# A change to a kernel

A Trainium2 kernel in raw Bass. Each change is traced through the code before it is run; then its result is given, and at the end why.

## The inputs

The reference program's inputs, by name, type and shape:

~~~text
x: float32 [128, 128, 128]
adj: float32 [128, 128, 128]
L0_gnn_epsilon: float32 []
L0_gnn_W1: float32 [128, 512]
L0_gnn_b1: float32 [512]
L0_gnn_rms_weight: float32 [512]
L0_gnn_W2: float32 [512, 128]
L0_gnn_b2: float32 [128]
L0_ffn_W_gat: float32 [128, 16]
L0_ffn_att_src: float32 [4, 4]
L0_ffn_att_dst: float32 [4, 4]
L0_ffn_b_gat: float32 [16]
L0_ffn_ln_gamma: float32 [16]
L0_ffn_ln_beta: float32 [16]
L0_ffn_W1: float32 [4, 128, 256]
L0_ffn_b1: float32 [4, 256]
L0_ffn_W2: float32 [4, 256, 128]
L0_ffn_b2: float32 [4, 128]
L0_ffn_edge_index: int32 [2, 524288]
L1_gnn_W: float32 [128, 128]
L1_gnn_a: float32 [256, 1]
L1_ffn_gate_w: float32 [128, 8]
L1_ffn_gate_b: float32 [8]
L1_ffn_W1: float32 [8, 128, 256]
L1_ffn_b1: float32 [8, 256]
L1_ffn_W2: float32 [8, 256, 128]
L1_ffn_b2: float32 [8, 128]
~~~

## The kernel

This version passes the check below. Parts that the changes do not touch are left out, as marked.

~~~python
from contextlib import ExitStack
import concourse.bass as bass
from concourse import mybir
F32 = mybir.dt.float32
U32 = mybir.dt.uint32
I32 = mybir.dt.int32
U16 = mybir.dt.uint16
BF16 = mybir.dt.bfloat16
ALU = mybir.AluOpType
ACT = mybir.ActivationFunctionType
AX = mybir.AxisListType
P = 128
# ... lines 13 to 19 left out
HC = HEADS * CH
ROW = HC + HEADS
TAB = HC + 2 * HEADS
GC = 9
GROUP = GC * P
RING = 4
PARTS = 3
class Scope:
# ... lines 28 to 33 left out
    def sb(self, name, shape, dt=F32):
        return self.ctx.enter_context(self.nc.sbuf_tensor(f"{self.tag}_{name}", shape, dt))
    def bank(self, name):
        return self.ctx.enter_context(self.nc.psum_tensor(f"{self.tag}_{name}", [P, 512], F32))
    def sem(self, name):
        return self.ctx.enter_context(self.nc.semaphore(f"{self.tag}_{name}"))
    def block(self):
        return self.ctx.enter_context(self.nc.Block())
class Done:
    def __init__(self, eng, sem):
        self.eng, self.sem, self.base, self.n = eng, sem, 0, 0
    def link(self, ins):
        self.n += 1
        ins.then_inc(self.sem, 1)
        self.eng.wait_ge(self.sem, self.base + self.n)
    def mark(self, ins):
        self.n += 1
        ins.then_inc(self.sem, 1)
    def wait(self):
        self.eng.wait_ge(self.sem, self.base + self.n)
# ... lines 54 to 62 left out
class Sorter:
    def __init__(self, v, own, bufs):
        self.me, self.v, self.bufs = Done(v, own), v, bufs
    def exchange(self, pos, lo, n, d, first=False, directed=False):
        v, me = self.v, self.me
        src, dst = self.bufs[pos][:, lo:lo + n], self.bufs[1 - pos][:, lo:lo + n]
        if directed:
            s = src.rearrange("p (a q t d) -> p a q t d", q=2, t=2, d=d)
            o = dst.rearrange("p (a q t d) -> p a q t d", q=2, t=2, d=d)
            for q in range(2):
                plain, negated = s[:, :, q, q, :], s[:, :, q, 1 - q, :]
                me.mark(v.scalar_tensor_tensor(out=o[:, :, q, 0, :], in0=negated, scalar=-1.0, in1=plain,
# ... lines 75 to 77 left out
                if q == 0:
                    me.mark(last)
# ... lines 80 to 82 left out
        if first:
            me.mark(v.scalar_tensor_tensor(out=o[:, :, 0, :], in0=s[:, :, 1, :], scalar=-1.0, in1=s[:, :, 0, :],
# ... lines 85 to 87 left out
        me.mark(v.tensor_tensor(o[:, :, 0, :], s[:, :, 0, :], s[:, :, 1, :], ALU.min))
        return v.tensor_tensor(o[:, :, 1, :], s[:, :, 0, :], s[:, :, 1, :], ALU.max)
def sort_edges(nc, edge_index, sorted_src, sorted_dst, tables, nodes):
# ... lines 91 to 97 left out
    with Scope(nc, "sort") as s:
# ... lines 99 to 108 left out
        ident = s.sb("ident", [P, P])
# ... lines 110 to 132 left out
        banks = [s.bank(f"bank{k}") for k in range(8)]
# ... lines 134 to 138 left out
        turned = s.sem("turned")
# ... lines 140 to 183 left out
        def _(pool):
            pool.memset(no_src[:, :], 0).then_inc(consts, 1)
            pool.memset(no_dst[:, :], 2 * CLASS).then_inc(consts, 1)
            pool.memset(ident[:, :], 0.0).then_inc(consts, 1)
            pool.memset(ones[:, :], 1.0).then_inc(consts, 1)
            pool.memset(sum_to_last[:, :], 0.0).then_inc(consts, 1)
            pool.iota(iota_p[:, :], [[0, 1]], base=0, channel_multiplier=1,
                      allow_small_or_imprecise_dtypes=True).then_inc(consts, 1)
            pool.iota(odd[:, :], [[0, 1]], base=0, channel_multiplier=1).then_inc(consts, 1)
            pool.iota(block_no[:, :], [[0, P]], base=0, channel_multiplier=1,
                      allow_small_or_imprecise_dtypes=True).then_inc(consts, 1)
            pool.iota(bound_row[:, :], [[P, 2 * blocks]], base=0, channel_multiplier=0,
                      allow_small_or_imprecise_dtypes=True).then_inc(consts, 1)
            pool.iota(bound_col[:, :], [[CLASS, 2]], base=0, channel_multiplier=P,
                      allow_small_or_imprecise_dtypes=True).then_inc(consts, 1)
            pool.iota(iota_g[:, :], [[1, gmax]], base=0, channel_multiplier=0,
                      allow_small_or_imprecise_dtypes=True).then_inc(consts, 1)
            pool.wait_ge(consts, 11)
            pool.affine_select(out=first_to_last[:, :], in_=ident[:, :], compare_op=ALU.not_equal, fill=1.0,
                               base=P - 1, pattern=[[-1, P]], channel_multiplier=1).then_inc(consts, 1)
            pool.affine_select(out=shift_up[:, :], in_=ident[:, :], compare_op=ALU.not_equal, fill=1.0,
                               base=-1, pattern=[[-1, P]], channel_multiplier=1).then_inc(consts, 1)
            pool.affine_select(out=upto[:, :], in_=ones[:, :], compare_op=ALU.is_ge, fill=0.0,
                               base=0, pattern=[[1, P]], channel_multiplier=-1).then_inc(consts, 1)
            pool.memset(sum_to_last[:, P - 1:P], 1.0).then_inc(consts, 1)
            pool.wait_ge(consts, 15)
            pool.affine_select(out=ident[:, :], in_=ident[:, :], compare_op=ALU.not_equal, fill=1.0,
                               base=0, pattern=[[-1, P]], channel_multiplier=1).then_inc(consts, 1)
        @block.tensor
        def _(pe):
            pe.wait_ge(consts, 16)
            for t in range(turns):
                keys = bufs[holds[t]]
                for h in range(2):
                    pe.wait_ge(half_ready, 2 * t + h + 1)
                    for q in range(4):
                        for c in range(4):
                            at = P * (16 * h + 4 * q + c)
                            mm = pe.transpose(banks[4 * h + q][:, P * c:P * c + P], keys[:, at:at + P], ident[:, :])
                        mm.then_inc(pe_turned, 1)
            pe.wait_ge(below_ready, 1)
            pe.matmul(banks[0][:, 0:2 * blocks], ones[:, :], below[:, :], start=True, stop=True)
            for u in range(2):
                mm = pe.matmul(banks[1][:, u:u + 1], below[:, P * u:P * u + P], ones[:, 0:1], start=True, stop=True)
            mm.then_inc(rows_summed, 1)
# ... lines 229 to 254 left out
        def _(act):
            n = 0
            for t in range(turns):
                keys = bufs[1 - holds[t]]
                for h in range(2):
                    for q in range(4):
                        n += 1
                        at = 512 * (4 * h + q)
                        act.wait_ge(pe_turned, n)
                        act.activation(keys[:, at:at + 512], banks[4 * h + q][:, :], ACT.Copy).then_inc(turned, 1)
        @block.vector
        def _(v):
# ... lines 267 to 271 left out
            me.mark(v.tensor_scalar(cls[:, :], src[:, :], float(nodes - 1), float(CLASS), ALU.is_equal, ALU.mult))
            me.mark(v.tensor_scalar(bufs[0][:, :], dst[:, :], float(nodes), float(2 * CLASS), ALU.is_ge, ALU.mult))
            me.mark(v.tensor_single_scalar(odd[:, :], odd[:, :], 1, ALU.bitwise_and))
            me.wait()
            me.mark(v.tensor_scalar(sign[:, 0:1], odd[:, :], -2.0, 1.0, ALU.mult, ALU.add))
            me.mark(v.tensor_scalar(sign[:, 1:2], odd[:, :], 2.0, -1.0, ALU.mult, ALU.add))
# ... lines 278 to 284 left out
            for t in range(2):
                me.mark(v.tensor_scalar(keys[:, :, t], made[:, :, t], sign[:, t:t + 1], None, ALU.mult))
# ... lines 287 to 295 left out
            def stages(pos, h, distances, directed=False, first=False):
                for n, d in enumerate(distances):
                    ins = sorter.exchange(pos, h * half, half, d, first=first and n == 0,
                                          directed=directed and n == 0)
                    pos ^= 1
                    if n < len(distances) - 1:
                        me.link(ins)
                return pos, ins
            for h in range(2):
                after, ins = stages(pos, h, [1 << j for j in reversed(range(row_bits - 1))])
                ins.then_inc(half_ready, 1)
            pos = after
            assert pos == holds[0]
            t = 0
            for k in levels:
                for h in range(2):
                    v.wait_ge(turned, 8 * t + 4 * h + 4)
                    after, ins = stages(1 - holds[t], h, [1 << j for j in reversed(range(k - row_bits))],
                                        directed=k < bits, first=True)
                    me.link(ins)
                pos = after
                me.link(sorter.exchange(pos, 0, cols, half))
                pos ^= 1
                for h in range(2):
                    after, ins = stages(pos, h, [P << j for j in reversed(range(4))])
                    ins.then_inc(half_ready, 1)
                t += 1
                assert after == holds[t]
                for h in range(2):
                    v.wait_ge(turned, 8 * t + 4 * h + 4)
                    after, ins = stages(1 - holds[t], h, [1 << j for j in reversed(range(7))])
                    ins.then_inc(half_ready, 1)
                t += 1
                assert after == holds[t]
            v.wait_ge(half_ready, 2 * turns + 2)
            ints = bufs[1 - final][:, :].bitcast(I32)
            me.mark(v.tensor_single_scalar(ints, bufs[final][:, :].bitcast(I32), LOW_BITS, ALU.logical_shift_right))
# ... lines 333 to 339 left out
            me.mark(v.tensor_scalar(bufs[1 - final][:, :], cls[:, :], float(2 * CLASS), 0.0, ALU.is_lt, ALU.add,
                                    accum_out=valid[:, :]))
            v.wait_ge(rows_summed, 1)
            v.tensor_scalar(row_of[:, :], banks[0][:, 0:2 * blocks], iota_p[:, 0:1], None, ALU.is_equal)\
                .then_inc(row_ready, 1)
            me.mark(v.tensor_copy(before_n[:, :], banks[1][:, 0:2]))
# ... lines 346 to 359 left out
            for u in range(2):
                ins = v.tensor_scalar(begin_diag[:, u, :], ident[:, :], begin[:, u:u + 1], None, ALU.mult)
                if u == 0:
                    me.mark(ins)
            ins.then_inc(diag_ready, 1)
# ... lines 365 to 368 left out
            for u in range(2):
                ins = v.tensor_scalar(offset[:, u, :], spans[:, :], end[:, u:u + 1], 0.0, ALU.is_lt, ALU.add,
                                      accum_out=n_win[:, u:u + 1])
                if u == 0:
                    me.mark(ins)
            ins.then_inc(n_ready, 1)
            v.wait_ge(first_done, 1)
            me.mark(v.memset(tables["first"][:, :, blocks:], n_edges))
            me.mark(v.tensor_copy(tables["first"][:, :, 0:blocks],
                                  banks[3][:, 0:2 * blocks].rearrange("p (u b) -> p u b", u=2)))
            v.wait_ge(n_summed, 1)
            me.mark(v.tensor_copy(upto_n[:, :], banks[1][:, 0:2]))
            me.mark(v.tensor_reduce(end[:, 0:1], banks[2][:, 0:2], AX.X, ALU.max))
            me.wait()
            me.mark(v.tensor_tensor(before_n[:, :], upto_n[:, :], n_win[:, :], ALU.subtract))
            me.mark(v.tensor_scalar(tables["count"][:, :], end[:, 0:1], 1.0, None, ALU.max))
# ... lines 385 to 388 left out
            for u in range(2):
                me.mark(v.tensor_scalar(offset[:, u, :], iota_g[:, :], upto_n[:, u:u + 1], None, ALU.is_lt))
# ... lines 391 to 396 left out
            for u in range(2):
                v.wait_ge(tables_done, u + 1)
                me.mark(v.tensor_scalar(tables["more"][:, u, :], banks[4 + 2 * u][:, 0:gmax], float(n_edges), None,
                                        ALU.add))
                me.mark(v.tensor_copy(tables["block"][:, u, :], banks[5 + 2 * u][:, 0:gmax]))
# ... lines 402 to 407 left out
        me.link(v.scalar_tensor_tensor(out=work, in0=work, scalar=-0.5, in1=x, op0=ALU.mult, op1=ALU.mult))
        me.link(v.scalar_tensor_tensor(out=y, in0=work, scalar=1.5, in1=y, op0=ALU.add, op1=ALU.mult))
def norm_rows(v, me, turn, src, stats, mv, rstd, out):
    v.sem_inc(turn, 1)
    for j in range(TB):
        me.mark(v.bn_stats(stats[:, j, :], src[j]))
    me.wait()
    v.sem_inc(turn, 1)
    for j in range(TB):
        me.mark(v.bn_aggr(mv[:, j, 0:2], stats[:, j, :]))
# ... lines 418 to 420 left out
    for j in range(TB):
        ins = v.tensor_scalar(out[:, j, :], src[j], mv[:, j, 0:1], rstd[:, j:j + 1], ALU.subtract, ALU.mult)
    return ins
def gin_layer(nc, x, adj, w, keep):
    tiles = x.shape[0]
# ... lines 426 to 429 left out
    with Scope(nc, "gin") as s:
        ident = s.sb("ident", [P, P])
# ... lines 432 to 452 left out
        b_h = [s.bank(f"b_h{k}") for k in range(TB)]
        b_ht = [s.bank(f"b_ht{k}") for k in range(2)]
        b_adj = b_agg = b_xt = s.bank("b_turn")
        b_o = b_p = s.bank("b_o")
# ... lines 457 to 485 left out
        def _(sp):
# ... lines 487 to 491 left out
            def load(t0, k):
                sp.dma_start(adj_sb[:, k, :, :], av[:, bass.ds(t0, TB), :]).then_inc(arrived[k], 16)
                sp.dma_start(x_keep[:, bass.ds(t0, TB), :], xv[:, bass.ds(t0, TB), :]).then_inc(arrived[k], 16)
            for k in range(2):
                load(k * TB, k)
            with sp.Fori(0, groups // 2 - 1) as i:
# ... lines 498 to 501 left out
        def _(pool):
            pool.memset(ident[:, :], 0.0).then_inc(consts, 1)
            pool.wait_ge(consts, 1)
            pool.affine_select(out=ident[:, :], in_=ident[:, :], compare_op=ALU.not_equal, fill=1.0,
                               base=0, pattern=[[-1, P]], channel_multiplier=1).then_inc(consts, 1)
        @block.tensor
        def _(pe):
            pe.wait_ge(weights, 16 * 7)
            pe.wait_ge(consts, 2)
            with pe.Fori(0, groups // 2) as i:
                for k in range(2):
                    g = 2 * i + k
                    pe.wait_ge(arrived[k], 32 * i + 32)
                    for j in range(TB):
                        mm = pe.transpose(b_adj[:, P * j:P * j + P], adj_sb[:, k, j, :], ident[:, :])
                    mm.then_inc(adj_turned, 1)
                    pe.wait_ge(adj_ready, g + 1)
                    pe.wait_ge(xn_ready, g + 1)
                    for j in range(TB):
                        mm = pe.matmul(b_agg[:, P * j:P * j + P], xn[:, j, :], adj_t[:, j, :],
                                       start=True, stop=True)
                    mm.then_inc(agg_done, 1)
# ... lines 524 to 526 left out
                    def turn_hidden(j):
# ... lines 528 to 530 left out
                        for c in range(HK):
                            mm = pe.transpose(b_ht[j % 2][:, P * c:P * c + P], hb[:, j, P * c:P * c + P],
                                              ident[:, :])
                        mm.then_inc(h_turned, 1)
                    turn_hidden(0)
                    for j in range(TB):
# ... lines 537 to 539 left out
                        for c in range(HK):
                            mm = pe.matmul(b_o[:, P * j:P * j + P], ht[:, j % 2, P * c:P * c + P], w2[:, c, :],
                                           start=(c == 0), stop=(c == HK - 1))
                        mm.then_inc(out_done, 1)
                    pe.wait_ge(norm_ready, g + 1)
                    for j in range(TB):
                        mm = pe.transpose(b_xt[:, P * j:P * j + P], xn[:, j, :], ident[:, :])
                    mm.then_inc(x_turned, 1)
                    pe.wait_ge(xt_kept, g + 1)
                    for j in range(TB):
                        mm = pe.matmul(b_p[:, HC * j:HC * j + HC], xt[:, j, :], wg[:, :], start=True, stop=True)
                    mm.then_inc(proj_done, 1)
        @block.scalar
        def _(act):
            act.wait_ge(weights, 16 * 7)
            with act.Fori(0, groups) as g:
                act.wait_ge(agg_done, g + 1)
                act.activation(flat(agg_t[:, :, :]), b_agg[:, :], ACT.Copy).then_inc(agg_ready, 1)
# ... lines 558 to 565 left out
                act.activation(flat(xt[:, :, :]), b_xt[:, :], ACT.Copy).then_inc(xt_ready, 1)
                act.activation(flat(xt_keep[:, bass.ds(g * TB, TB), :]), b_xt[:, :], ACT.Copy).then_inc(xt_kept, 1)
        @block.vector
        def _(v):
# ... lines 570 to 573 left out
            with v.Fori(0, groups // 2) as i:
                for k in range(2):
                    g = 2 * i + k
                    me.base, me.n = per * g, 0
                    src = x_keep[:, bass.ds(g * TB, TB), :]
# ... lines 579 to 581 left out
                    v.scalar_tensor_tensor(
                        out=adj_t[:, :, :], in0=over(ident[:, :].unsqueeze(1), [P, TB, P]),
# ... lines 584 to 605 left out
                    v.tensor_copy(proj_keep[:, bass.ds(g * TB, TB), 0:HC],
                                  b_p[:, 0:TB * HC].rearrange("p (a b) -> p a b", a=TB)).then_inc(proj_kept, 1)
                    n = me.n
            assert n == per, n
def edge_attention(nc, w, sorted_src, sorted_dst, tables, table, keep):
    tiles = keep["x"].shape[1]
# ... lines 612 to 616 left out
    E = CH
    LOOK = PARTS * HEADS
    SUM = PARTS * ROW
    with Scope(nc, "att") as s:
        ident = s.sb("ident", [P, P])
        iota_b = s.sb("iota_b", [P, P], BF16)
        node_no = s.sb("node_no", [P, 2, tiles + RING])
        base_no = s.sb("base_no", [P, tiles + RING])
# ... lines 625 to 628 left out
        beta = s.sb("beta", [P, HC])
        self_e = s.sb("self_e", [P, tiles, HEADS])
        hub_e = s.sb("hub_e", [P, tiles, HEADS])
        far = s.sb("far", [P, tiles, HEADS])
        rest = hub_e
        far_parts = s.sb("far_parts", [P, tiles + 1, PARTS, HEADS], BF16)
        hub_row = s.sb("hub_row", [P, TAB])
        hub = s.sb("hub", [P, tiles + RING])
        more_hub = s.sb("more_hub", [P, tiles])
        work = s.sb("work", [P, tiles, 2])
        small = s.sb("small", [P, tiles])
        small2 = s.sb("small2", [P, tiles])
        rs = s.sb("rs", [P, tiles])
        top = s.sb("top", [P, HEADS])
        top_sb = s.sb("top_sb", [P, HEADS])
        idx = s.sb("idx", [P, RING, GC], I32)
# ... lines 645 to 650 stand in the diff
        got = s.sb("got", [P, RING, GC, TAB])
        oh = s.sb("oh", [P, 2, GC, P], BF16)
        oht = s.sb("oht", [P, 2, GC, P], BF16)
        look = s.sb("look", [P, GC, HEADS])
        msg = s.sb("msg", [P, GC, ROW])
        left = s.sb("left", [P, GC, ROW])
        parts = s.sb("parts", [P, 2, GC, PARTS, ROW], BF16)
        added = s.sb("added", [P, ROW])
        more_count = s.sb("more_count", [P, 1])
        space = [a[:, :, :, :].rearrange("p k c n -> p (k c n)").bitcast(F32) for a in (oh, oht)]
        scores, *pick = [a.rearrange("p (t f) -> p t f", f=E) for a in
# ... lines 662 to 669 stand in the diff
        top_all = s.sem("top_all")
        shifted = s.sem("shifted")
        exps_done = s.sem("exps_done")
        table_out = s.sem("table_out")
        hub_in = s.sem("hub_in")
        more_in = s.sem("more_in")
# ... lines 676 to 681 stand in the diff
        more_free = s.sem("more_free")
        rows_in = [s.sem(f"rows_in{k}") for k in range(RING)]
        wide_in = [s.sem(f"wide_in{k}") for k in range(2)]
        gathered = [s.sem(f"gathered{k}") for k in range(RING)]
        turn = s.sem("turn")
        turn_s = s.sem("turn_s")
# ... lines 688 to 693 stand in the diff
        sum_done = s.sem("sum_done")
        diff_ready = s.sem("diff_ready")
        diff_exp = s.sem("diff_exp")
        block = s.block()
        rounds = tiles // RING
        def rows_at(array, at):
            return array[bass.ds(at, GROUP), :].rearrange("(p c) o -> p (c o)", p=P)
        def wide_at(at):
            return sorted_dst[bass.ds(at, GROUP), :].rearrange("n o -> o n").broadcast_to([P, GROUP])
        def count_of(eng):
            return eng.value_load(tables["count"][0:1, 0:1], min_val=1, max_val=gmax)
        @block.sync
        def _(sp):
            for dst, src, n in ((att_src, "att_src", HC), (att_dst, "att_dst", HC), (b_gat, "b_gat", HC),
                                (gamma, "ln_gamma", HC), (beta, "ln_beta", HC)):
                sp.dma_start(dst[:, :], rows_of(w[src], n)).then_inc(weights, 16)
            sp.wait_ge(exps_done, 2)
            sp.dma_start(table.rearrange("(t n) f -> n t f", n=P), hk[:, :, :]).then_inc(table_out, 16)
            sp.wait_ge(table_out, 16)
            sp.dma_start(hub_row[:, :], table[nodes - 1:nodes, :].broadcast_to([P, TAB])).then_inc(hub_in, 16)
            n = count_of(sp)
            with sp.Fori(0, n) as g:
                at = [sp.value_load(more[0:1, u, bass.ds(g, 1)], min_val=0, max_val=n_edges) for u in range(2)]
                sp.wait_ge(more_free, g + 1)
# ... lines 718 to 747 stand in the diff
                    sp.sem_inc(turn_s, 1)
                    sp.wait_ge(gathered[k], (16 * GC) * i + 16 * GC)
                    sp.sem_inc(turn_s, 1)
                    rows(later, k)
# ... lines 752 to 758 stand in the diff
            pool.iota(iota_b[:, :], [[1, P]], base=0, channel_multiplier=0,
                      allow_small_or_imprecise_dtypes=True).then_inc(consts, 1)
            pool.iota(node_no[:, :, :], [[CLASS, 2], [P, tiles + RING]], base=0, channel_multiplier=1,
                      allow_small_or_imprecise_dtypes=True).then_inc(consts, 1)
            pool.iota(base_no[:, :], [[P, tiles + RING]], base=0, channel_multiplier=0,
                      allow_small_or_imprecise_dtypes=True).then_inc(consts, 1)
            pool.wait_ge(consts, 4)
            pool.affine_select(out=ident[:, :], in_=ident[:, :], compare_op=ALU.not_equal, fill=1.0,
                               base=0, pattern=[[-1, P]], channel_multiplier=1).then_inc(consts, 1)
            pool.wait_ge(top_ready, 1)
            pool.partition_all_reduce(top_sb[:, :], top[:, :], P, bass.bass_isa.ReduceOp.max).then_inc(top_all, 1)
            pool.wait_ge(table_out, 16)
            def gather(k, done):
                for c in range(GC):
                    pool.indirect_dma_start(
                        out=got[:, k, c, :], out_offset=None, in_=table,
                        in_offset=bass.IndirectOffsetOnAxis(ap=idx[:, k, c:c + 1].bitcast(U32), axis=0))\
                        .then_inc(done, 16)
            n = count_of(pool)
            with pool.Fori(0, n) as g:
                pool.wait_ge(more_in, 32 * g + 32)
                pool.sem_inc(turn, 1)
                gather(0, more_got)
                pool.wait_ge(more_got, (16 * GC) * g + 16 * GC)
                pool.sem_inc(turn, 1)
            pool.wait_ge(more_free, n + 1)
            for k in range(RING - 1):
                pool.wait_ge(rows_in[k], 32)
                pool.sem_inc(turn, 1)
                gather(k, gathered[k])
            with pool.Fori(0, rounds) as i:
                for k in range(RING):
                    m = (k + RING - 1) % RING
                    pool.wait_ge(rows_in[m], 32 * i + (32 if k == 0 else 64))
                    pool.wait_ge(msg_ready, RING * i + k + 1)
                    pool.sem_inc(turn, 1)
                    gather(m, gathered[m])
            for k in range(RING):
                pool.wait_ge(gathered[k], (16 * GC) * rounds + (16 * GC if k < RING - 1 else 0))
                pool.sem_inc(turn, 1)
        @block.tensor
        def _(pe):
            pe.wait_ge(consts, 5)
            def look_up(blk, k, bank, done):
                for c in range(GC):
                    mm = pe.matmul(bank[:, LOOK * c:LOOK * c + LOOK], oht[:, k, c, :],
                                   far_parts[:, bass.ds(blk, 1), :, :].rearrange("p o a h -> p (o a h)"),
                                   start=True, stop=True)
                mm.then_inc(done, 1)
            def scatter(k, bank, done):
                for c in range(GC):
                    mm = pe.matmul(bank[:, 0:SUM], oh[:, k % 2, c, :],
# ... lines 811 to 833 stand in the diff
            act.activation(hk[:, :, HC + HEADS:TAB], hk[:, :, HC:HC + HEADS], ACT.Exp, scale=SLOPE)\
                .then_inc(exps_done, 1)
            act.wait_ge(exps_done, 1)
# ... lines 837 to 842 stand in the diff
        def _(v):
# ... lines 844 to 849 stand in the diff
            me.link(v.tensor_tensor(prod[:, :, :], h, over(att_src[:, :].unsqueeze(1), T3), ALU.mult))
            me.link(v.tensor_reduce(near_e, prod[:, :, :].rearrange("p t (h c) -> p t h c", c=CH), AX.X, ALU.add))
            v.tensor_reduce(top[:, :], near_e.rearrange("p t h -> p h t"), AX.X, ALU.max).then_inc(top_ready, 1)
            me.link(v.tensor_tensor(prod[:, :, :], h, over(att_dst[:, :].unsqueeze(1), T3), ALU.mult))
            me.link(v.tensor_reduce(far[:, :, :], prod[:, :, :].rearrange("p t (h c) -> p t h c", c=CH),
                                    AX.X, ALU.add))
            v.wait_ge(top_all, 1)
            top_b = over(top_sb[:, :].unsqueeze(1), T2)
            v.tensor_tensor(near_e, near_e, top_b, ALU.subtract).then_inc(shifted, 1)
            me.link(v.tensor_tensor(far[:, :, :], far[:, :, :], top_b, ALU.add))
            v.tensor_single_scalar(far[:, :, :], far[:, :, :], 0.0, ALU.max).then_inc(shifted, 1)
            me.mark(v.memset(hub[:, :], 0.0))
            me.mark(v.memset(more_hub[:, :], 0.0))
            me.mark(v.memset(far_parts[:, tiles:tiles + 1, :, :], 0.0))
            v.wait_ge(exps_done, 3)
            me.link(v.tensor_copy(far_parts[:, 0:tiles, 0, :], far[:, :, :]))
# ... lines 866 to 868 left out
                                    ALU.subtract))
            me.link(v.tensor_tensor(self_e[:, :, :], far_e, far[:, :, :], ALU.mult))
            me.link(v.tensor_tensor(self_e[:, :, :], self_e[:, :, :], near_e, ALU.max))
            me.link(v.tensor_copy(acc[:, :, HC:ROW], self_e[:, :, :]))
            me.link(v.tensor_tensor(acc[:, :, 0:HC].rearrange("p t (h c) -> p t h c", c=CH),
                                    h.rearrange("p t (h c) -> p t h c", c=CH),
                                    over(self_e[:, :, :].unsqueeze(3), [P, tiles, HEADS, CH]), ALU.mult))
            v.wait_ge(hub_in, 16)
            me.link(v.tensor_tensor(hub_e[:, :, :], far[:, :, :], over(hub_row[:, HC + HEADS:TAB].unsqueeze(1), T2),
                                    ALU.mult))
            me.link(v.tensor_tensor(hub_e[:, :, :], hub_e[:, :, :], over(hub_row[:, HC:HC + HEADS].unsqueeze(1), T2),
                                    ALU.max))
            def one_hots(k):
                for c in range(GC):
                    ins = v.tensor_scalar(oh[:, k % 2, c, :], iota_b[:, :], low[:, k % 2, c:c + 1], None, ALU.is_equal)
                return ins
# ... lines 885 to 894 stand in the diff
                                                                                     a=PARTS), AX.X, ALU.add))
                me.link(v.tensor_tensor(look[:, :, :], look[:, :, :], got[:, k, :, HC + HEADS:TAB], ALU.mult))
                me.link(v.tensor_tensor(msg[:, :, HC:ROW], look[:, :, :], got[:, k, :, HC:HC + HEADS], ALU.max))
                me.link(v.tensor_tensor(msg[:, :, 0:HC].rearrange("p c (h f) -> p c h f", f=CH),
                                        got[:, k, :, 0:HC].rearrange("p c (h f) -> p c h f", f=CH),
                                        over(msg[:, :, HC:ROW].unsqueeze(3), [P, GC, HEADS, CH]), ALU.mult))
                me.link(v.tensor_copy(part[:, :, 0, :], msg[:, :, :]))
                me.link(v.tensor_tensor(left[:, :, :], msg[:, :, :], part[:, :, 0, :], ALU.subtract))
                me.link(v.tensor_copy(part[:, :, 1, :], left[:, :, :]))
                return v.tensor_tensor(part[:, :, 2, :], left[:, :, :], part[:, :, 1, :], ALU.subtract)
            def add_sum(blk, bank):
                me.link(v.tensor_reduce(added[:, :], bank[:, 0:SUM].rearrange("p (a f) -> p f a", a=PARTS),
                                        AX.X, ALU.add))
                here = acc[:, bass.ds(blk, 1), :].rearrange("p a f -> p (a f)")
                return v.tensor_tensor(here, here, added[:, :], ALU.add)
            head = me.n
# ... lines 911 to 920 stand in the diff
                me.link(v.tensor_tensor(hub_here, hub_here, more_count[:, :], ALU.add))
                v.wait_ge(more_in, 32 * g + 32)
                me.link(lows(blk[0], 0))
                one_hots(0).then_inc(more_oh, 1)
                v.wait_ge(more_look, g + 1)
                v.wait_ge(more_got, (16 * GC) * g + 16 * GC)
                messages(0, b_d[0]).then_inc(more_msg, 1)
                v.wait_ge(more_sum, g + 1)
# ... lines 929 to 940 stand in the diff
            def plain(i, k):
                b = RING * i + k
                v.wait_ge(rows_in[k], 32 * i + 32)
                lows(b, k).then_inc(low_done, 1)
                v.wait_ge(low_done, b + 1)
                one_hots(k).then_inc(oh_ready, 1)
            def blocks(i, peeled):
# ... lines 948 to 954 stand in the diff
                    if k or not peeled:
                        v.wait_ge(sum_done, b)
                        me.mark(add_sum(b - 1, b_s[(k - 1) % 2]))
# ... lines 958 to 964 stand in the diff
            per = 9 * RING
            with v.Fori(1, rounds) as i:
                me.base, me.n = head + per * (i - 1), 0
                blocks(i, False)
                assert me.n == per, me.n
            me.base, me.n = head + per * (rounds - 1), 0
# ... lines 971 to 977 stand in the diff
            fin.link(v.tensor_tensor(acc[:, :, HC:ROW], acc[:, :, HC:ROW], hub_e[:, :, :], ALU.add))
            for q in range(HEADS):
                part = prod[:, :, CH * q:CH * q + CH]
                fin.link(v.tensor_tensor(part, over(hub_e[:, :, q:q + 1], [P, tiles, CH]),
                                         over(hub_row[:, CH * q:CH * q + CH].unsqueeze(1), [P, tiles, CH]), ALU.mult))
            fin.link(v.tensor_tensor(acc[:, :, 0:HC], acc[:, :, 0:HC], prod[:, :, :], ALU.add))
            acc_h = acc[:, :, 0:HC].rearrange("p t (h c) -> p t h c", c=CH)
            fin.link(v.tensor_scalar(acc[:, :, HC:ROW], acc[:, :, HC:ROW], 1e-16, None, ALU.add))
            fin.link(v.reciprocal(self_e[:, :, :], acc[:, :, HC:ROW]))
            fin.link(v.tensor_tensor(prod[:, :, :].rearrange("p t (h c) -> p t h c", c=CH), acc_h,
                                     over(self_e[:, :, :].unsqueeze(3), [P, tiles, HEADS, CH]), ALU.mult))
            fin.link(v.tensor_tensor(prod[:, :, :], prod[:, :, :], over(b_gat[:, :].unsqueeze(1), T3), ALU.add))
            fin.link(v.tensor_reduce(small[:, :], prod[:, :, :], AX.X, ALU.add))
            fin.link(v.tensor_scalar(small[:, :], small[:, :], 1.0 / HC, None, ALU.mult))
            fin.link(v.tensor_tensor(prod[:, :, :], prod[:, :, :], over(small[:, :].unsqueeze(2), T3), ALU.subtract))
# ... lines 993 to 1013 left out
def top_two(v, me, scores, pick, first, second, work):
    E = scores.shape[2]
    tiles = scores.shape[1]
    BIG = 3.0e38
    found, eq, = work[:, :, 0], work[:, :, 1]
    for r, (mask, best) in enumerate(((pick[0], first), (pick[1], second))):
# ... lines 1020 to 1022 left out
        for e in range(E):
            me.link(v.tensor_tensor(eq, src[:, :, e], best[:, :], ALU.is_equal))
# ... lines 1025 to 1029 left out
def dense_attention(nc, adj, w, keep):
    x_keep, xt_keep, logits_keep = keep["x"], keep["xt"], keep["logits"]
    tiles = x_keep.shape[1]
    groups = tiles // TB
    E = w["gate_w"].shape[1]
    with Scope(nc, "gat") as s:
        ident = s.sb("ident", [P, P])
# ... lines 1037 to 1060 left out
        b_x = s.bank("b_x")
        b_h = s.bank("b_h")
        b_a = s.bank("b_a")
        b_o = s.bank("b_o")
        b_xt = s.bank("b_xt")
        b_p = s.bank("b_p")
# ... lines 1067 to 1093 left out
        def _(sp):
# ... lines 1095 to 1100 left out
            with sp.Fori(0, groups // 2 - 1) as i:
                for k in range(2):
                    sp.wait_ge(adj_used, 2 * i + k + 1)
                    sp.dma_start(adj_sb[:, k, :, :], av[:, bass.ds(2 * TB * i + 2 * TB + k * TB, TB), :])\
                        .then_inc(arrived[k], 16)
        @block.gpsimd
        def _(pool):
            pool.memset(ident[:, :], 0.0).then_inc(consts, 1)
            pool.wait_ge(consts, 1)
            pool.affine_select(out=ident[:, :], in_=ident[:, :], compare_op=ALU.not_equal, fill=1.0,
                               base=0, pattern=[[-1, P]], channel_multiplier=1).then_inc(consts, 1)
            with pool.Fori(0, groups) as g:
                pool.wait_ge(xt2_ready, g + 1)
                pool.tensor_copy(xt_keep[:, bass.ds(g * TB, TB), :], xt[:, :, :]).then_inc(xt_kept, 1)
        @block.tensor
        def _(pe):
            pe.wait_ge(weights, 16 * 5)
            pe.wait_ge(consts, 2)
            with pe.Fori(0, groups) as g:
                pe.wait_ge(xn_ready, g + 1)
                for j in range(TB):
                    mm = pe.transpose(b_x[:, P * j:P * j + P], xn[:, j, :], ident[:, :])
                mm.then_inc(xn_turned, 1)
                pe.wait_ge(xt_ready, g + 1)
                for j in range(TB):
                    mm = pe.matmul(b_h[:, P * j:P * j + P], xt[:, j, :], wh[:, :], start=True, stop=True)
                mm.then_inc(h_done, 1)
                pe.wait_ge(att_ready, g + 1)
                for j in range(TB):
                    mm = pe.transpose(b_a[:, P * j:P * j + P], att[:, j, :], ident[:, :])
                mm.then_inc(att_turned, 1)
                pe.wait_ge(att_t_ready, g + 1)
                for j in range(TB):
                    mm = pe.matmul(b_o[:, P * j:P * j + P], att_t[:, j, :], h[:, j, :], start=True, stop=True)
                mm.then_inc(out_done, 1)
                pe.wait_ge(norm_ready, g + 1)
                for j in range(TB):
                    mm = pe.transpose(b_xt[:, P * j:P * j + P], xn[:, j, :], ident[:, :])
                mm.then_inc(x_turned, 1)
                pe.wait_ge(xt2_ready, g + 1)
                for j in range(TB):
                    mm = pe.matmul(b_p[:, E * j:E * j + E], xt[:, j, :], gw[:, :], start=True, stop=True)
                mm.then_inc(proj_done, 1)
        @block.scalar
        def _(act):
            with act.Fori(0, groups) as g:
                act.wait_ge(xn_turned, g + 1)
                act.wait_ge(xt_kept, g + 1)
                act.activation(flat(xt[:, :, :]), b_x[:, :], ACT.Copy).then_inc(xt_ready, 1)
                act.wait_ge(h_done, g + 1)
                act.activation(flat(h[:, :, :]), b_h[:, :], ACT.Copy).then_inc(h_ready, 1)
                act.wait_ge(max_ready, g + 1)
                for j in range(TB):
                    ins = act.activation(att[:, j, :], lg[:, j, :], ACT.Exp, bias=negmax[:, j:j + 1],
                                         accum_out=den[:, j:j + 1])
                ins.then_inc(att_ready, 1)
                act.wait_ge(att_turned, g + 1)
                act.activation(flat(att_t[:, :, :]), b_a[:, :], ACT.Copy).then_inc(att_t_ready, 1)
# ... lines 1159 to 1161 left out
                act.activation(flat(xt[:, :, :]), b_xt[:, :], ACT.Copy).then_inc(xt2_ready, 1)
        @block.vector
        def _(v):
# ... lines 1165 to 1167 left out
            v.sem_inc(xt_kept, 1)
# ... lines 1169 to 1171 left out
            with v.Fori(0, groups // 2) as i:
                for k in range(2):
                    g = 2 * i + k
                    me.base, me.n = 1 + per * g, 0
                    src = x_keep[:, bass.ds(g * TB, TB), :]
# ... lines 1177 to 1184 left out
                    for j in range(TB):
                        me.mark(v.tensor_scalar(lg[:, j, :], adj_sb[:, k, j, :], 0.0, sc2[:, j:j + 1],
                                                ALU.is_gt, ALU.mult))
                    me.mark(v.tensor_scalar(off[:, :, :], adj_sb[:, k, :, :], 0.0, NEG, ALU.is_le, ALU.mult))
# ... lines 1189 to 1195 left out
                    for j in range(TB):
                        me.mark(v.tensor_scalar(hp[:, j, :], b_o[:, P * j:P * j + P], rden[:, j:j + 1], None,
# ... lines 1198 to 1207 left out
                    v.tensor_tensor(logits_keep[:, bass.ds(g * TB, TB), :],
# ... lines 1209 to 1211 left out
            assert n == per, n
def experts(nc, tag, w, keep, softmax_gates, out):
    W1, b1, W2, b2 = w["W1"], w["b1"], w["W2"], w["b2"]
    E, D, H = W1.shape
    HK = H // P
    x_keep, xt_keep, gates = keep["x"], keep["xt"], keep["gates"]
    tiles = x_keep.shape[1]
    groups = tiles // TB
    N = TB * P
    with Scope(nc, tag) as s:
        ident = s.sb("ident", [P, P])
# ... lines 1223 to 1230 left out
        b_z = [s.bank(f"b_z{k}") for k in range(4)]
        b_y = [s.bank(f"b_y{k}") for k in range(2)]
        b_g = s.bank("b_g")
        b_b = s.bank("b_b")
# ... lines 1235 to 1252 left out
        def _(sp):
# ... lines 1254 to 1258 left out
            if out is not None:
                ov = out.rearrange("t n d -> n t d")
                with sp.Fori(0, groups) as g:
                    sp.wait_ge(y_added, g * E + E)
                    sp.dma_start(ov[:, bass.ds(g * TB, TB), :], x_keep[:, bass.ds(g * TB, TB), :])\
# ... lines 1264 to 1266 left out
        def _(pool):
            pool.memset(ident[:, :], 0.0).then_inc(consts, 1)
            pool.wait_ge(consts, 1)
            pool.affine_select(out=ident[:, :], in_=ident[:, :], compare_op=ALU.not_equal, fill=1.0,
                               base=0, pattern=[[-1, P]], channel_multiplier=1).then_inc(consts, 1)
        @block.tensor
        def _(pe):
            pe.wait_ge(weights, 64)
            pe.wait_ge(consts, 2)
            with pe.Fori(0, groups) as g:
                def up(e):
                    for c in range(HK):
# ... lines 1279 to 1281 left out
                        pe.matmul(b_z[n % 4][:, :], w1[:, e, P * c:P * c + P],
                                  flat(xt_keep[:, bass.ds(g * TB, TB), :]), start=True, stop=True)\
                            .then_inc(z_done, 1)
                def down(e):
# ... lines 1286 to 1288 left out
                    for j in range(TB):
                        for c in range(HK):
                            mm = pe.matmul(b_y[e % 2][:, P * j:P * j + P], hid[e % 2][:, c, P * j:P * j + P],
                                           w2[:, e * HK + c, :], start=(c == 0), stop=(c == HK - 1))
                    mm.then_inc(y_done, 1)
                up(0)
                pe.wait_ge(gate_ready, g + 1)
                for j in range(TB):
                    mm = pe.transpose(b_g[0:E, P * j:P * j + P], gate[:, j, :], ident[:, :])
                mm.then_inc(gate_turned, 1)
                up(1)
                pe.wait_ge(gate_t_ready, g + 1)
                for j in range(TB):
                    mm = pe.matmul(b_b[:, P * j:P * j + P], gate_t[:, P * j:P * j + P], b2r[:, :],
                                   start=True, stop=True)
                mm.then_inc(bias_done, 1)
# ... lines 1305 to 1311 left out
        def _(act):
# ... lines 1313 to 1316 left out
            with act.Fori(0, groups) as g:
# ... lines 1318 to 1326 left out
        def _(v):
# ... lines 1328 to 1347 left out
            with v.Fori(0, groups) as g:
                me.base, me.n = first + per * g, 0
                xs = x_keep[:, bass.ds(g * TB, TB), :]
                v.tensor_copy(gate[:, :, :], gates[:, bass.ds(g * TB, TB), 0:E]).then_inc(gate_ready, 1)
# ... lines 1352 to 1355 left out
                for e in range(E):
                    v.wait_ge(y_done, g * E + e + 1)
                    for j in range(TB):
                        ins = v.scalar_tensor_tensor(out=acc[:, j, :] if e < E - 1 else xs[:, j, :],
                                                     in0=b_y[e % 2][:, P * j:P * j + P], scalar=gate[:, j, e:e + 1],
                                                     in1=acc[:, j, :], op0=ALU.mult, op1=ALU.add)
                        if e < E - 1 and j < TB - 1:
                            me.mark(ins)
                    if e < E - 1:
                        ins.then_inc(y_added, 1)
                        me.wait()
                        v.wait_ge(y_added, g * E + e + 1)
                    else:
                        ins.then_inc(y_added, 1)
                        v.wait_ge(y_added, g * E + e + 1)
                        v.sem_inc(turn, 1)
def network(nc, t, out):
    x, adj = t["x"], t["adj"]
    tiles = x.shape[0]
# ... lines 1375 to 1379 left out
    with Scope(nc, "keep") as s:
        keep = {"gates": s.sb("gates", [P, tiles, CH])}
        gmax = n_edges // GROUP + 1
        tables = {"first": s.sb("first", [P, 2, tiles + RING], I32), "more": s.sb("more", [P, 2, gmax], I32),
# ... lines 1384 to 1428 left out
~~~

## The check

Each version is built for the chip and then run in the instruction-level simulator with its race detector on. The run must end, and the outputs must be finite and agree with the reference within bounds. A version can fail by a data race, a semaphore race, a deadlock, NaN or inf, wrong values, a read of memory that it has not written, or a refusal by the build. The simulator fills memory that was never written with NaN and refuses most reads of bytes that still belong to an earlier tile.

## Change 1, to the kernel above

~~~diff
--- before.py
+++ after.py
@@ -645,6 +645,7 @@
         to = s.sb("to", [P, RING, GC], U16)
         low = s.sb("low", [P, 2, GC])
         wide = s.sb("wide", [P, 2, 2, GROUP], U16)
+        ident_b = s.sb("ident_b", [P, P], BF16)
         prod = wide[:, :, :, :].rearrange("p k u n -> p (k u n)").bitcast(F32)[:, 0:tiles * HC]\
             .rearrange("p (t f) -> p t f", f=HC)
         same = s.sb("same", [P, GROUP], BF16)
@@ -662,8 +663,10 @@
                          (space[0][:, 0:tiles * E], space[0][:, tiles * E:2 * tiles * E], space[1][:, 0:tiles * E])]
         b_d = [s.bank(f"b_d{k}") for k in range(2)]
         b_s = [s.bank(f"b_s{k}") for k in range(2)]
+        b_t = [s.bank(f"b_t{k}") for k in range(3)]
         weights = s.sem("weights")
         consts = s.sem("consts")
+        bf_ready = s.sem("bf_ready")
         own = s.sem("own")
         scored = s.sem("scored")
         top_ready = s.sem("top_ready")
@@ -676,6 +679,8 @@
         more_wide = s.sem("more_wide")
         more_got = s.sem("more_got")
         more_oh = s.sem("more_oh")
+        more_turned = s.sem("more_turned")
+        more_oht = s.sem("more_oht")
         more_look = s.sem("more_look")
         more_msg = s.sem("more_msg")
         more_sum = s.sem("more_sum")
@@ -688,6 +693,7 @@
         low_done = s.sem("low_done")
         hub_done = s.sem("hub_done")
         oh_ready = s.sem("oh_ready")
+        oh_turned = s.sem("oh_turned")
         oht_ready = s.sem("oht_ready")
         look_done = s.sem("look_done")
         msg_ready = s.sem("msg_ready")
@@ -718,30 +724,26 @@
                 sp.sem_inc(turn_s, 1)
                 sp.dma_start(idx[:, 0, :], rows_at(sorted_src, at[0])).then_inc(more_in, 16)
                 sp.dma_start(to[:, 0, :], rows_at(sorted_dst, at[0])).then_inc(more_in, 16)
-                for u in range(2):
-                    sp.dma_start(wide[:, 0, u, :], wide_at(at[u])).then_inc(more_wide, 16)
+                sp.dma_start(wide[:, 0, 1, :], wide_at(at[1])).then_inc(more_wide, 16)
             def at_block(u, b):
                 return sp.value_load(first[0:1, u, bass.ds(b, 1)], min_val=0, max_val=n_edges)
             def rows(at, k):
                 sp.dma_start(idx[:, k, :], rows_at(sorted_src, at)).then_inc(rows_in[k], 16)
                 sp.dma_start(to[:, k, :], rows_at(sorted_dst, at)).then_inc(rows_in[k], 16)
             def wides(at, k):
-                for u in range(2):
-                    sp.dma_start(wide[:, k, u, :], wide_at(at[u])).then_inc(wide_in[k], 16)
+                sp.dma_start(wide[:, k, 1, :], wide_at(at)).then_inc(wide_in[k], 16)
             at = [[at_block(u, b) for u in range(2)] for b in range(RING)]
             sp.wait_ge(more_free, n + 1)
             sp.sem_inc(turn_s, 1)
             for k in range(RING):
                 rows(at[k][0], k)
             for k in range(2):
-                wides(at[k], k)
+                wides(at[k][1], k)
             with sp.Fori(0, rounds) as i:
                 for k in range(RING):
                     b = RING * i + k
-                    soon, later = [at_block(u, b + 2) for u in range(2)], at_block(0, b + RING)
+                    soon, later = at_block(1, b + 2), at_block(0, b + RING)
                     sp.wait_ge(hub_done, b + 2)
-                    sp.sem_inc(turn_s, 1)
-                    sp.wait_ge(oht_ready, b + 1)
                     sp.sem_inc(turn_s, 1)
                     wides(soon, k % 2)
                     sp.wait_ge(low_done, b + 1)
@@ -752,7 +754,7 @@
             for k in range(RING):
                 sp.wait_ge(rows_in[k], 32 * rounds + 32)
             for k in range(2):
-                sp.wait_ge(wide_in[k], 32 * (tiles // 2) + 32)
+                sp.wait_ge(wide_in[k], 16 * (tiles // 2) + 16)
         @block.gpsimd
         def _(pool):
             pool.memset(ident[:, :], 0.0).then_inc(consts, 1)
@@ -811,23 +813,34 @@
                                    parts[:, k % 2, c, :, :].rearrange("p a f -> p (a f)"),
                                    start=(c == 0), stop=(c == GC - 1))
                 mm.then_inc(done, 1)
+            def turn_one_hots(k, done):
+                for c in range(GC):
+                    mm = pe.matmul(b_t[c // 4][:, P * (c % 4):P * (c % 4) + P], oh[:, k % 2, c, :], ident_b[:, :],
+                                   start=True, stop=True)
+                mm.then_inc(done, 1)
+            pe.wait_ge(bf_ready, 1)
             n = count_of(pe)
             with pe.Fori(0, n) as g:
                 pe.wait_ge(more_oh, g + 1)
+                turn_one_hots(0, more_turned)
                 blk = pe.value_load(block_no[0:1, 0, bass.ds(g, 1)], min_val=0, max_val=tiles - 1)
+                pe.wait_ge(more_oht, g + 1)
                 look_up(blk, 0, b_d[0], more_look)
                 pe.wait_ge(more_msg, g + 1)
                 scatter(0, b_s[0], more_sum)
+            pe.wait_ge(oh_ready, 1)
+            turn_one_hots(0, oh_turned)
             pe.wait_ge(oht_ready, 1)
             look_up(0, 0, b_d[0], look_done)
             with pe.Fori(0, rounds) as i:
                 for k in range(RING):
                     b = RING * i + k
+                    pe.wait_ge(msg_ready, b + 2)
+                    scatter(k, b_s[k % 2], sum_done)
+                    pe.wait_ge(oh_ready, b + 2)
+                    turn_one_hots(k + 1, oh_turned)
                     pe.wait_ge(oht_ready, b + 2)
                     look_up(b + 1, (k + 1) % 2, b_d[(k + 1) % 2], look_done)
-                    pe.wait_ge(oh_ready, b + 1)
-                    pe.wait_ge(msg_ready, b + 2)
-                    scatter(k, b_s[k % 2], sum_done)
         @block.scalar
         def _(act):
             act.wait_ge(shifted, 1)
@@ -837,6 +850,21 @@
             act.activation(hk[:, :, HC:HC + HEADS], hk[:, :, HC:HC + HEADS], ACT.Exp).then_inc(exps_done, 1)
             act.wait_ge(shifted, 2)
             act.activation(far[:, :, :], far[:, :, :], ACT.Exp, scale=SLOPE - 1.0).then_inc(exps_done, 1)
+            def keep_turned(k, done):
+                for q in range(3):
+                    ins = act.activation(oht[:, k, 4 * q:min(4 * q + 4, GC), :].rearrange("p c n -> p (c n)"),
+                                         b_t[q][:, 0:P * min(4, GC - 4 * q)], ACT.Copy)
+                ins.then_inc(done, 1)
+            n = count_of(act)
+            with act.Fori(0, n) as g:
+                act.wait_ge(more_turned, g + 1)
+                keep_turned(0, more_oht)
+            act.wait_ge(oh_turned, 1)
+            keep_turned(0, oht_ready)
+            with act.Fori(0, rounds) as i:
+                for k in range(RING):
+                    act.wait_ge(oh_turned, RING * i + k + 2)
+                    keep_turned((k + 1) % 2, oht_ready)
             act.wait_ge(diff_ready, 1)
             act.activation(small2[:, :], small2[:, :], ACT.Exp).then_inc(diff_exp, 1)
         @block.vector
@@ -844,6 +872,7 @@
             me = Done(v, own)
             v.wait_ge(weights, 16 * 5)
             v.wait_ge(consts, 5)
+            v.tensor_copy(ident_b[:, :], ident[:, :]).then_inc(bf_ready, 1)
             h = hk[:, :, 0:HC]
             near_e, far_e = hk[:, :, HC:HC + HEADS], hk[:, :, HC + HEADS:TAB]
             T2, T3 = [P, tiles, HEADS], [P, tiles, HC]
@@ -885,10 +914,6 @@
             def lows(blk, k):
                 return v.tensor_scalar(low[:, k % 2, :], to[:, k, :], base_no[:, bass.ds(blk, 1)], None,
                                        ALU.subtract)
-            def turned_one_hots(blk, k):
-                return v.tensor_scalar(oht[:, k, :, :].rearrange("p c n -> p n c"),
-                                       wide[:, k, 0, :].rearrange("p (n c) -> p n c", c=GC),
-                                       node_no[:, 0, bass.ds(blk, 1)], None, ALU.is_equal)
             def messages(k, bank):
                 part = parts[:, k % 2, :, :, :]
                 me.link(v.tensor_reduce(look[:, :, :], bank[:, 0:GC * LOOK].rearrange("p (c a h) -> p c h a", c=GC,
@@ -911,10 +936,9 @@
             v.sem_inc(more_free, 1)
             n = count_of(v)
             with v.Fori(0, n) as g:
-                me.base, me.n = head + 13 * g, 0
+                me.base, me.n = head + 12 * g, 0
                 blk = [v.value_load(block_no[0:1, u, bass.ds(g, 1)], min_val=0, max_val=tiles - 1) for u in range(2)]
-                v.wait_ge(more_wide, 32 * g + 32)
-                me.mark(turned_one_hots(blk[0], 0))
+                v.wait_ge(more_wide, 16 * g + 16)
                 me.link(v.tensor_scalar(same[:, :], wide[:, 0, 1, :], node_no[:, 1, bass.ds(blk[1], 1)], 0.0,
                                         ALU.is_equal, ALU.add, accum_out=more_count[:, :]))
                 hub_here = more_hub[:, bass.ds(blk[1], 1)]
@@ -929,12 +953,11 @@
                 me.mark(add_sum(blk[0], b_s[0]))
                 me.wait()
                 v.sem_inc(more_free, 1)
-                assert me.n == 13, me.n
-            me.base, me.n = head + 13 * n, 0
-            def turned(i, k):
+                assert me.n == 12, me.n
+            me.base, me.n = head + 12 * n, 0
+            def count_hub(i, k):
                 b = RING * i + k
-                v.wait_ge(wide_in[k % 2], 32 * (2 * i + k // 2 + 1))
-                turned_one_hots(b, k % 2).then_inc(oht_ready, 1)
+                v.wait_ge(wide_in[k % 2], 16 * (2 * i + k // 2 + 1))
                 v.wait_ge(hub_done, b + 1)
                 v.tensor_scalar(same[:, :], wide[:, k % 2, 1, :], node_no[:, 1, bass.ds(b, 1)], 0.0,
                                 ALU.is_equal, ALU.add, accum_out=hub[:, bass.ds(b, 1)]).then_inc(hub_done, 1)
@@ -948,7 +971,7 @@
                 for k in range(RING):
                     b = RING * i + k
                     after = i + (k + 1) // RING, (k + 1) % RING
-                    turned(*after)
+                    count_hub(*after)
                     v.wait_ge(look_done, b + 1)
                     v.wait_ge(gathered[k], (16 * GC) * i + 16 * GC)
                     messages(k, b_d[k % 2]).then_inc(msg_ready, 1)
@@ -958,7 +981,7 @@
                     plain(*after)
             v.sem_inc(msg_ready, 1)
             v.sem_inc(hub_done, 1)
-            turned(0, 0)
+            count_hub(0, 0)
             plain(0, 0)
             blocks(0, True)
             head = me.base + me.n
@@ -971,7 +994,7 @@
             v.wait_ge(sum_done, tiles)
             me.link(add_sum(tiles - 1, b_s[(tiles - 1) % 2]))
             for k in range(2):
-                v.wait_ge(wide_in[k], 32 * (tiles // 2) + 32)
+                v.wait_ge(wide_in[k], 16 * (tiles // 2) + 16)
             fin = Done(v, s.sem("own2"))
             fin.link(v.tensor_tensor(hub[:, 0:tiles], hub[:, 0:tiles], more_hub[:, :], ALU.add))
             fin.link(v.tensor_tensor(hub_e[:, :, :], hub_e[:, :, :], over(hub[:, 0:tiles].unsqueeze(2), T2), ALU.mult))
~~~

### Trace

1. The hunks in order.
 - New SBUF `ident_b` [P,P] BF16, 256 B per partition.
 - Three new banks `b_t`; new semaphores `bf_ready`, `more_turned`, `more_oht`, `oh_turned`.
 - SP loads only `wide[:, k, 1, :]`. `wide_in` and `more_wide` counts halve, and SP's wait on `oht_ready` goes with one `sem_inc(turn_s, 1)`.
 - PE gains `turn_one_hots`, and its round body becomes scatter, turn, look_up instead of look_up, scatter.
 - ACT gains `keep_turned` and two loops.
 - Vector writes `ident_b`, loses `turned_one_hots`, and counts 12 instead of 13 per extra group. `turned` becomes `count_hub`.

2. Banks and operands. 2 `b_d` + 2 `b_s` + 3 `b_t` = 7 of 8. Chunks c = 0..8 go to banks 0,0,0,0,1,1,1,1,2, at columns up to 511. ACT reads 512, 512 and 128 columns. Both matmul operands are bf16 SBUF, the output is fp32 PSUM, and ACT writes bf16 to SBUF. The Trainium skill's PSUM page allows the fp32 output in PSUM and ACT's reads of it. Each matmul is its own closed group in disjoint columns, so clearing bits by `start=True` harms nothing.

3. Is the transpose the same array? `rows_at` puts edge p*9+c at partition p, chunk c, so `oh[p,c,node]` turns into `oht[node,c,p]`. The old code read edge n*9+c into `oht[node,c,n]`. Equal, and 0/1 survives bf16 exactly.

4. `ident_b` is written by Vector after `wait_ge(consts, 5)`. PE waits `bf_ready` 1 before the first use.

5. Extra loop, trip g. Vector `one_hots(0)` gives `more_oh` g+1; PE turns slot 0 and signals `more_turned`; ACT copies and signals `more_oht` g+1; PE looks up, and Vector passes `more_look`. The next `b_t` write comes after PE waited `more_oht`. Vector rewrites `oh[0]` after `more_sum` g+1. Counts: same 1, hub 2, lows 3, messages 7 links to 10, add_sum 2 to 12. The assertion holds. `more_wide` has one load of 16 per trip.

6. Round entry. `sem_inc(msg_ready)` = 1; `sem_inc(hub_done)` = 1; `count_hub(0,0)` makes hub_done 2; `plain(0,0)` makes oh_ready 1. PE turns 0 (oh_turned 1), ACT gives oht_ready 1, look_done becomes 1.
 Trip b=0: Vector counts block 1, passes look_done 1, signals msg_ready 2, then `plain` makes oh_ready 2. PE passes msg_ready 2, scatters 0 (sum_done 1), passes oh_ready 2, turns block 1 (oh_turned 2), ACT makes oht_ready 2, look_done 2.
 Trip b=5: Vector needs look_done 6, given at PE's trip 4; msg_ready 7 releases scatter 5; Vector needs sum_done 5, given at PE's trip 4; oh_ready 7 releases the turn of block 6. There is no cycle. For k=3, `turn_one_hots(4)` uses `k % 2` = 0, which is right.

7. Slot reuse. Can ACT overwrite `oht[(b+1)%2]` while look_up(b-1) still reads it? ACT waits oh_turned b+2, attached to a matmul issued after that look_up, and the Trainium skill's TensorE page says matmuls complete in program order. Closed. Can PE overwrite `b_t` under ACT's read? Before turning b+1 PE has passed oht_ready b+1, on ACT's last copy of block b; ACT is strict FIFO. Closed. Vector writes `oh[(b+1)%2]` after sum_done b, so scatter(b-1) and its earlier turn are finished. `b_d[(b+1)%2]` is rewritten after msg_ready b+2, later than the messages of b-1.

8. SP. `wides(soon, k % 2)` for b+2 waits hub_done b+2, which is count_hub(b) finished: the only remaining reader of `wide[:, b%2]`. Thus the removed `oht_ready` wait guarded a read that no longer exists. Load b is number b//2+1 in its slot, so 16*(2*i + k//2 + 1) fits, and the end count 16*(tiles//2)+16 fits. No printed line waits on `turn_s`. Vector's count stays 9 per block (7+2), matching `per`.

9. The tail. The last PE trip is b = tiles-1: `scatter(k, ..., sum_done)` brings sum_done to tiles, then `turn_one_hots(k + 1, oh_turned)` reads `oh[:, 0]`, ACT writes `oht[:, 0]`, and look_up(tiles) reads it. Which Vector wait covers these? Its last look wait is look_done tiles; after the loops it waits `sum_done, tiles` and `wide_in`. Formerly look_up(tiles) stood before the last scatter, so sum_done tiles covered every reader of `oh` and `oht`. Now sum_done tiles precedes the last turn, the ACT copy and the look_up.

10. Does anything write those bytes? `space` is `oh` and `oht` viewed as F32; `scores` is `space[0][:, 0:tiles * E]`, starting in `oh[:, 0]`, and one `pick` array is `space[1][:, 0:tiles * E]`, starting in `oht[:, 0]`. `top_two(v, me, scores, pick, ...)` uses them on Vector, and they can only be filled after the rounds. The even slot 0 is exactly what the dummy block `tiles` uses, since tiles is a multiple of RING. The lines that fill `scores` are within 993 to 1013, left out.

11. Could another edge order it? ACT reaches `wait_ge(diff_ready, 1)` only after its loop, but diff_exp returns to Vector after the picks that feed the difference, too late for writes to `scores` and `pick`. The fin chain waits only on Vector's own semaphore and gives elapsed time, no edge to PE or ACT. A wait on look_done tiles+1 in the omitted lines would close it; the diff adds none, and the former order did not need one.

12. Weighing. The rounds, counts, layouts and banks hold. The open fault is the reuse of `oh`/`oht` as `scores`/`pick` while the last PE turn and look_up and the last ACT copy are unordered with Vector. A race report is expected; finite correct values would likely result otherwise. The remaining doubt is the unprinted tail.

Verdict before the run: it fails with a data race (chance of passing: 36 in 100).

### Result

The version failed with a data race.

~~~text
RaceCondition: Single-core race (core 0)
WRITE(att_oh) without proper synchronization with prior op READ(att_oh) which is PE instruction #5626, but this WRITE is only synchronized with PE instructions through #5625.
Prior Instruction I-3712 :  PE Matmult wait:S[att_oh_ready]>=R[PE_tmp_3699] out=[dt.float32@att_b_t0_set:[[512, 128], [1, 128]]] in=[dt.bfloat16@att_ident_b_set:[[128, 128], [1, 128]], dt.bfloat16@att_oh_set:[[2304, 128], [1, 128]]] start_tensor_calc=True stop_tensor_calc=True tile_size=(128, 128) tile_position=(0, 0) 
Current Instruction I-4634 : DVE TensorReduce wait:S[att_own2]>=32 out=[dt.float32@att_oh_set:[[1152, 128], [1, 512]]] in=[dt.float32@att_wide_set:[[2304, 128], [16, 128], [1, 4], [4, 4]]] op=AluOpType.add axis=AxisListType.X  update:S[att_own2]++1
Prior Instruction Traceback:
  File
~~~

## Trying a fix

Steps 9 to 11 hold: PE instruction #5626, the last `turn_one_hots` reading `att_oh`, is unordered with the DVE TensorReduce I-4634 at `att_own2` 32. Vector stops at `look_done` tiles; waiting for tiles + 1 also covers the ACT copy and look_up(tiles) on `oht`.

~~~diff
--- before.py
+++ after.py
@@ -993,4 +993,5 @@
             me.base, me.n = head + per * (rounds - 1), 0
             v.wait_ge(sum_done, tiles)
+            v.wait_ge(look_done, tiles + 1)
             me.link(add_sum(tiles - 1, b_s[(tiles - 1) % 2]))
             for k in range(2):
~~~

`look_done` gets one increment before PE's loop and one per trip, so tiles + 1 is reached. The last look_up waits `oht_ready` tiles + 1, which follows the ACT copy, which follows the last turn, so every reader and writer of `oh` and `oht` is covered. PE and ACT need nothing from Vector past this wait, so no deadlock arises. No space or `me` count changes. The small remaining risk is a hidden fault in the left-out tail. Chance of passing: 91 in 100.

The patched version passed the check.

The run confirms that the one added wait clears the report; the patched version was not run on a chip. It cures the fault. It gives up the overlap of the last `add_sum` with the dummy block's turn, copy and look_up. By the printed code, moving the scatter behind the turn and the look_up on PE would also mend it; that was not run. "PE and ACT need nothing from Vector" past this wait is too wide: `act.wait_ge(diff_ready, 1)` does wait for a later signal. It stands after ACT's loop, so the copies and look_ups that the new wait needs do not depend on it, and no cycle forms.

## Why change 1 failed

A semaphore wait covers only what its increment is ordered after. Before the change look_up(tiles) stood ahead of the last scatter, whose increment covered it. The Trainium skill's overview calls unsynchronised concurrent access a real hazard. The turn's read feeds only a discarded block; ACT's write to `oht` could spoil a `pick` array if ACT lags a long Vector chain, so harm on a chip is unclear (not run).

The trace in hindsight. The verdict before the run was right. Step 9 decided it, by asking what the last wait still covers once scatter precedes the turn; step 10 supplied the aliasing. The recounts hold: 12 per extra group, 9 per block and 7 of 8 banks.

Steps 10 and 11 rested on left-out lines for the filling of `scores`, for the place of diff_exp after the picks, and for the absence of a closing wait. The message settles the first and the last. The pass of the patched version settles that no other race is reported. Whether the failing version's values would differ remains not run.

To carry over. When work on an engine is reordered so that a prefetch for a dummy last block follows the increment a tail wait uses, recount which instructions that wait still covers. Check every view that later reuses the buffers the dummy block reads or writes.
